# A change to a kernel

A Trainium2 kernel in raw Bass. Each change is traced through the code before it is run; then its result is given, and at the end why.

## The inputs

From the reference program:

~~~python
kernel_name = 'mk_adj_preln_d2_adj_r2_d8d229'
~~~

The reference program's inputs, by name, type and shape:

~~~text
x: float32 [3327, 256]
adj: float32 [3327, 3327]
L0_gnn_W: float32 [256, 256]
L0_gnn_b: float32 [256]
L1_gnn_W1: float32 [256, 64]
L1_gnn_W2: float32 [64, 64]
L1_gnn_W3: float32 [256, 64]
L1_gnn_U1: float32 [2, 256, 256]
L1_gnn_U2: float32 [2, 256, 256]
L1_gnn_U3: float32 [2, 256, 256]
L1_gnn_gamma: float32 [256]
L1_gnn_beta: float32 [256]
~~~

## The kernel

This version passes the check below. Parts that the changes do not touch are left out, as marked.

~~~python
import math
import numpy as np
import concourse.bass as bass
from concourse import mybir
class Idx:
    def __init__(self, g, off, base=0, unroll=2):
        self.g, self.off, self.base, self.unroll = g, off, base, unroll
        self.static = isinstance(g, int)
        self.t = unroll * g + off
        self.n = unroll * g + (off + base)
        self.slot = off % 2
        self.third = off % 3
        self.use = unroll // 2 * g + (off + base) // 2
# ... lines 14 to 18 left out
    def ring(self, per, c):
        s = per * (self.off + self.base) + c
        return s % 2, per * (self.unroll // 2) * self.g + s // 2
def gnn_program(nc, x, adj, W, b, W1, W2, W3, U1, U2, U3, gamma, beta, out):
    f32, f16, i32 = mybir.dt.float32, mybir.dt.float16, mybir.dt.int32
    ALU, ACT, AX = mybir.AluOpType, mybir.ActivationFunctionType, mybir.AxisListType
    P = 128
# ... lines 26 to 34 left out
    CW = 512
# ... lines 36 to 51 left out
    SEGMENTS = (8, 16)
    SORTED = (24, 40)
# ... lines 54 to 59 left out
    GMAX, RMAX = max(SEGMENTS), max(SORTED)
# ... lines 61 to 70 left out
    LOOKS = 3
# ... lines 72 to 81 left out
    def sb(name, shape, dt):
        return nc.alloc_sbuf_tensor(name, shape, dt)
# ... lines 84 to 144 left out
    xf_sb = [sb(f"xf_sb{u}", [P, D], f32) for u in range(2)]
    xb_sb = [sb(f"xb_sb{u}", [P, D], f32) for u in range(2)]
    xo_sb = [sb(f"xo_sb{u}", [P, D], f32) for u in range(2)]
    xk_sb = sb("xk_sb", [P, D], f32)
    zt = sb("zt", [P, 6, P], f32)
    y_sb = [sb(f"y_sb{u}", [P, D], f32) for u in range(2)]
    qs = [sb(f"qs{u}", [P, P], f32) for u in range(2)]
    qo = sb("qo", [DA, P], f32)
    negmax = [sb(f"negmax{u}", [P, 1], f32) for u in range(3)]
    points = [sb(f"points{u}", [P, 2, KMAX], f32) for u in range(3)]
    thr = [v[:, 0, :] for v in points]
    mass = [v[:, 1, :] for v in points]
    targets = [sb(f"target{u}", [P, 1], f32) for u in range(3)]
    nucleus_pad = sb("nucleus_pad", [P, 1], f32)
    factor = sb("factor", [P, 1], f32)
    least = sb("least", [P, 2, KMAX], f32)
    most = sb("most", [P, 2, KMAX], f32)
    ends = sb("ends", [P, 4], f32)
    lo_t, hi_t, lo_m, hi_m = (ends[:, n:n + 1] for n in range(4))
    lows, highs = ends[:, 1:3], ends[:, 0:4:3]
    lower, upper = ends[:, 0:4:2], ends[:, 1:4:2]
    cur = sb("cur", [P, 2], f32)
    is_lower = sb("is_lower", [P, 1], i32)
    is_upper = sb("is_upper", [P, 1], i32)
    frac = sb("frac", [P, 4], f32)
    ones8 = sb("ones8", [P, 8], f32)
    ties = sb("ties", [P, 1], f32)
    flaw = sb("flaw", [P, 1], f32)
    top8 = sb("top8", [P, 8], f32)
    take8 = sb("take8", [P, 8], f32)
    run9 = sb("run9", [P, 9], f32)
    run8 = sb("run8", [P, 8], f32)
    took = sb("took", [P, 1], f32)
    left_max = sb("left_max", [P, 1], f32)
    below_sum = sb("below_sum", [P, 1], f32)
    rough_t = [sb(f"rough_t{u}", [P, max(ROUGH)], f32) for u in range(3)]
    minus_t = [sb(f"minus_t{u}", [P, MOST], f32) for u in range(3)]
# ... lines 182 to 187 stand in the diff
    small = junk_v[:, :].bitcast(f32)
    widths = (8 * GMAX,) * 5 + (RMAX, RMAX + 1, RMAX, RMAX, GMAX, 2 * NL)
    starts = [sum(widths[:k]) for k in range(len(widths))]
    ones_r, cand, rest, same, rank, top, run, taken, left, full, peaks = (small[:, a:a + w] for a, w in zip(starts, widths))
    pairs = [nc.alloc_psum_tensor(f"banks{2 * i}", [P, 2 * CW], f32) for i in range(4)]
    bank = [pairs[i // 2][:, i % 2 * CW:(i % 2 + 1) * CW] for i in range(8)]
    pt_ps = [pairs[1], pairs[0]]
    def key_tiles(s, t, n):
        h = t // HT
        c = (s * HT + t - h * HT) * P
        return keys[h * DA:(h + 1) * DA, c:c + n * P]
    def bank16(i):
        return bank[i].bitcast(f16)
    class Chain:
        def __init__(self, eng, name, base=0):
            self.eng, self.sem, self.base, self.count = eng, sem(name), base, 0
        def link(self, ins, hold=False):
            self.count += 1
            ins.then_inc(self.sem, 1)
            self.eng.wait_ge(self.sem, self.base + self.count)
            if hold:
                nc.vector.memset(tick[:, 0:1], 0.0)
        def add(self, ins):
            self.count += 1
            ins.then_inc(self.sem, 1)
        def wait(self):
            self.eng.wait_ge(self.sem, self.base + self.count)
        def all_done(self):
            self.eng.wait_ge(self.sem, self.base + self.count)
            nc.vector.memset(tick[:, 0:1], 0.0)
    def inverse_deviation(dve, call, name, base, scale, t0, t1):
        ch = Chain(dve, name, base=base)
        ts = slice(t0, t1)
        ch.link(nc.vector.tensor_scalar(ve[:, ts], mv[:, ts, 1], EPS, None, ALU.add))
        dve.sem_inc(sem("ln_var"), 1)
        dve.wait_ge(sem("ln_sqrt"), call + 1)
        ch.link(nc.vector.reciprocal(sd[:, ts], sd[:, ts]))
        ch.link(nc.vector.tensor_tensor(lt[:, ts], sd[:, ts], sd[:, ts], ALU.mult))
        ch.link(nc.vector.tensor_tensor(lt[:, ts], lt[:, ts], ve[:, ts], ALU.mult))
        ch.link(nc.vector.tensor_scalar(lt[:, ts], lt[:, ts], -0.5 * scale, 1.5 * scale, ALU.mult, ALU.add))
# ... lines 228 to 230 left out
        ch = inverse_deviation(dve, call, "ln_chain", 7 * call, scale, t0, t1)
# ... lines 232 to 236 left out
    def degrees(dve):
        ch = Chain(dve, "mid_chain")
        dve.wait_ge(sem("consts"), 2)
        dve.wait_ge(sem("colsum"), T + 1)
        ch.link(nc.vector.tensor_tensor(colsum[:, T - 1:T], colsum[:, T - 1:T], padone[:, :], ALU.add))
        ch.link(nc.vector.reciprocal(rdeg[:, :, 0], colsum[:, :]))
        ch.link(nc.vector.tensor_scalar(lt[:, :], colsum[:, :], 1.0, 1e-12, ALU.add, ALU.max))
        ch.link(nc.vector.reciprocal(cinv[:, :, 0], lt[:, :]))
        ch.link(nc.vector.tensor_scalar(lt[:, :], rowsum[:, :, 0], 1.0, 1e-12, ALU.add, ALU.max))
        ch.link(nc.vector.reciprocal(rinv[:, :, 0], lt[:, :]))
        ch.link(nc.vector.tensor_tensor(lt[:, :], lt[:, :], cinv[:, :, 0], ALU.mult))
        ch.link(nc.vector.tensor_reduce(ratio[:, :], lt[:, :], AX.X, ALU.max))
        nc.vector.tensor_scalar(ratio[:, :], ratio[:, :], 1.0, None, ALU.max).then_inc(sem("ratio"), 1)
    def residuals(dve, t0, t1):
        dve.wait_ge(sem("hw_done"), t1)
        for t in range(t0, t1):
            nc.vector.scalar_tensor_tensor(out=x_all[:, t, :], in0=xa[:, t, :], scalar=rdeg[:, t, :],
                                           in1=x_all[:, t, :], op0=ALU.mult, op1=ALU.add).then_inc(sem("x1"), 1)
# ... lines 255 to 265 left out
    def sweep(eng, first, loop_from, groups, last, body, base=0, unroll=2):
# ... lines 267 to 288 left out
    with nc.Block() as block:
# ... lines 290 to 341 left out
        def _(act):
            layernorm_sqrt(act, 0, 0, XH)
            act.wait_ge(sem("w1t_psum"), 1)
            nc.scalar.activation(w1t_sb[:, :, :].rearrange("p k c -> p (k c)"), bank[4][0:DA, 0:KD * P], ACT.Copy).then_inc(sem("w1t"), 1)
            act.wait_ge(sem("wq_psum"), 1)
            nc.scalar.activation(wqk_sb[:, :, 0:DA], bank[5][:, 0:KD * DA].rearrange("p (k c) -> p k c", c=DA), ACT.Copy).then_inc(sem("wq"), 1)
            act.wait_ge(sem("adj_pad"), 2)
            def body(i):
# ... lines 350 to 360 left out
                if k.inside(T):
                    act.wait_ge(sem("aggT_psum"), k.n + 1)
                    nc.scalar.activation(zt[:, 0:KD, :], bank[4][:, 0:KD * P].rearrange("p (k c) -> p k c", c=P), ACT.Copy,
                                         scale=1.0 / SCALE).then_inc(sem("aggT"), 1)
                if i.inside(T):
                    act.wait_ge(sem2("agg_psum")[i.slot], i.use + 1)
                    act.wait_ge(sem2("agg_sum")[i.slot], i.use)
                    nc.scalar.activation(t256[i.slot][:, 0, :], bank[2 + i.slot][:, D:2 * D], ACT.Copy)\
# ... lines 369 to 387 left out
        def _(dve):
# ... lines 389 to 410 left out
            def column_sums(j):
# ... lines 412 to 414 left out
                nc.vector.tensor_reduce(cs_tmp[:, :], at[j.slot][:, :, 0:cols], AX.X, ALU.add).then_inc(sem("cs_tmp"), 1)
                dve.wait_ge(sem("cs_tmp"), j.n + 1)
                nc.vector.tensor_tensor(colsum[:, :], colsum[:, :], cs_tmp[:, :], ALU.add).then_inc(sem("colsum"), 1)
            def body(i):
# ... lines 419 to 424 left out
                if i.inside(T):
                    dve.wait_ge(sem2("agg_lo")[i.slot], i.use + 1)
                    dve.wait_ge(sem2("agg_used")[i.slot], i.use)
                    nc.vector.tensor_tensor(xf_sb[i.slot][:, :], bank[2 + i.slot][:, 0:D], t256[i.slot][:, 0, :], ALU.add)\
                        .then_inc(sem2("agg_sum")[i.slot], 1)
                k = i + -1
                if k.inside(T):
                    dve.wait_ge(sem("hw_psum"), k.n + 1)
                    nc.vector.scalar_tensor_tensor(out=xa[:, k.t, :], in0=b_bc, scalar=rowsum[:, k.t, :],
                                                   in1=bank[5][:, 0:D], op0=ALU.mult, op1=ALU.add).then_inc(sem("hw_done"), 1)
# ... lines 435 to 439 left out
            for q in range(0, len(DVE_SPLIT), 2):
                two = [(u, DVE_SPLIT[q + u]) for u in range(2) if q + u < len(DVE_SPLIT)]
                for u, t in two:
                    ch.add(nc.vector.tensor_scalar(xf_sb[u][:, :], x_all[:, t, :], ly[:, t, :], lb[:, t, :], ALU.mult, ALU.add))
                ch.wait()
                for u, t in two:
                    ch.add(nc.vector.tensor_scalar(parts[:, t, 0:D], xf_sb[u][:, :], 0.0, None, ALU.max))
# ... lines 447 to 453 left out
        def _(pe):
# ... lines 455 to 457 left out
            for k in range(KD):
                last = nc.tensor.transpose(bank[4][0:DA, k * P:(k + 1) * P], w1_sb[:, k, :], ident[:, :])
            last.then_inc(sem("w1t_psum"), 1)
            pe.wait_ge(sem("w1t"), 1)
            for k in range(KD):
                last = nc.tensor.matmul(bank[5][:, k * DA:(k + 1) * DA], w1t_sb[:, k, :], w2_sb, start=True, stop=True)
            last.then_inc(sem("wq_psum"), 1)
            pe.wait_ge(sem("wq"), 1)
            def body(i):
# ... lines 467 to 477 left out
                if k.inside(T):
                    pe.wait_ge(sem2("agg_sum")[k.slot], k.use + 1)
                    for c in range(KD):
                        last = nc.tensor.transpose(bank[4][:, c * P:(c + 1) * P], xf_sb[k.slot][:, c * P:(c + 1) * P], ident[:, :])
                    last.then_inc(sem("aggT_psum"), 1)
                if i.inside(T):
                    pe.wait_ge(sem2("at_ready")[i.slot], NH * (i.use + 1))
                    pe.wait_ge(sem2("agg_sum")[i.slot], i.use)
                    for t in range(T):
# ... lines 487 to 491 left out
                        last = nc.tensor.matmul(bank[2 + i.slot][:, :], at[i.slot][:, t, :], parts[:, t, :],
                                                start=(t == 0), stop=(t == T - 1))
                    last.then_inc(sem2("agg_psum")[i.slot], 1)
                if k.inside(T):
                    pe.wait_ge(sem("aggT"), k.n + 1)
                    pe.sem_inc(sem2("agg_used")[k.slot], 1)
                    pe.wait_ge(sem("hw_done"), k.n)
                    for c in range(KD):
                        last = nc.tensor.matmul(bank[5][:, 0:D], zt[:, c, :], w_sb[:, c, :], start=(c == 0), stop=(c == KD - 1))
# ... lines 501 to 503 left out
    with nc.Block() as block:
# ... lines 505 to 524 left out
        def _(dve):
# ... lines 526 to 536 left out
            for g, (t0, n) in enumerate(GROUPS):
# ... lines 538 to 544 left out
                nc.vector.tensor_copy(q4[g % 2][:, 0:n * P], bank[4 + g % 2][0:DA, 0:n * P]).then_inc(sem("q_out"), 1)
                nc.vector.tensor_copy(key_tiles(0, t0, n), bank[4 + g % 2][DA:2 * DA, 0:n * P]).then_inc(sem("k_out"), 1)
# ... lines 547 to 554 left out
        def _(act):
            layernorm_sqrt(act, 2, 0, HT)
            act.wait_ge(sem("ln_ready"), 3)
            def turned(g):
# ... lines 559 to 562 left out
                for c in range(KD):
                    nc.scalar.activation(xT[g % 2][:, c, 0:n], bank[2 * (g % 2) + c][:, 0:n], ACT.Copy).then_inc(sem("XT"), 1)
# ... lines 565 to 577 left out
        def _(pe):
            def turn(g):
# ... lines 580 to 583 left out
                for c in range(KD):
                    for t in range(n):
                        last = nc.tensor.transpose(bank[2 * (g % 2) + c][:, t * P:(t + 1) * P], xa[:, t0 + t, c * P:(c + 1) * P], ident[:, :])
                last.then_inc(sem("XT_psum"), 1)
            turn(0)
            for g, (t0, n) in enumerate(GROUPS):
# ... lines 590 to 595 left out
                for c in range(KD):
                    last = nc.tensor.matmul(bank[4 + g % 2][:, 0:n * P], wqk_sb[:, c, :], xT[g % 2][:, c, 0:n * P],
                                            start=(c == 0), stop=(c == KD - 1))
                last.then_inc(sem("qk_psum"), 1)
    def diffusion_step(s):
        first = s == 0
        AB, EARLY, SUB = ACT_BISECTIONS[s], EARLY_BISECTIONS[s], ROUGH[s]
        G, R = SEGMENTS[s], SORTED[s]
        def S(name):
            return sem(f"step_{name}")
# ... lines 606 to 612 left out
        def after(eng, name, i, per=1, more=0):
            if not i.static or i.n > 0:
                eng.wait_ge(S(name), per * i.n + more)
        z_sb = xk_sb[:, :]
        POOL_SEGMENTS = 5
        LOW = POOL_SEGMENTS * ((N + 1) // G)
        nxt = Idx(0, 0, T, 6)
        with nc.Block() as block:
            @block.sync
            def _(sp):
                def body(i):
                    j, k = i + 1, i + -1
                    if j.inside(T):
                        after(sp, "sx_psum", j + -1)
                        sp.dma_start(at[j.slot][:, :, :].rearrange("p t c -> p (t c)"), adjT_d[dyn(j)])\
                            .then_inc(S2("at_loaded")[j.slot], 16)
                    for ahead in ((2, 3) if i.static and i.t == -2 else (3,)):
                        m = i + ahead
                        if first and T <= m.t < T + 2:
                            after(sp, "negmax", m + -1)
# ... lines 633 to 635 left out
                        if m.inside(T) and m.t >= 2:
                            after(sp, "negmax", m + -1)
# ... lines 638 to 690 left out
            def _(pool):
                if first:
                    for v in pb:
                        nc.gpsimd.memset(v[:, N:NP], 0.0).then_inc(S("p_pad"), 1)
                def add_z(k):
                    pool.wait_ge(S("z_copy"), k.t + 1)
                    pool.wait_ge(S2("y_loaded")[k.slot], 16 * (k.use_here + 1))
                    nc.gpsimd.tensor_tensor(y_sb[k.slot][:, :], z_sb, y_sb[k.slot][:, :], ALU.add).then_inc(S("y_sum"), 1)
                def goal(j):
                    u = j.third
                    pool.wait_ge(S("exp"), j.n + 1)
                    share = nucleus_pad[:, :] if j.t == T - 1 else NUCLEUS
                    nc.gpsimd.tensor_scalar(targets[u][:, :], mass[u][:, 0:1], share, None, ALU.mult)
                    ch.link(nc.gpsimd.tensor_scalar(over[u][:, 5:6], mass[u][:, 0:1], (NUCLEUS - 1.0) * WSUB / N, None, ALU.mult))
                def level(j, e):
                    if not j.inside(T) or e >= LEVELS[s][j.t]:
                        return
                    u, last, f = j.third, e == LEVELS[s][j.t] - 1, e - SUB
                    if e == 0:
                        goal(j)
                    o, g = over[u], f + 1
                    t = rough_t[u][:, e:e + 1] if f < 0 else thr[u][:, 2 + f:3 + f]
                    up, down = math.exp(MOVES[s][e]), math.exp(-MOVES[s][e])
                    pool.wait_ge(S3("sums")[u], levels_before(s, j.t) + e + 1)
                    ch.link(nc.gpsimd.tensor_scalar(o[:, 2:3], o[:, 1:2], float(WSUB if f < 0 else N), t, ALU.add, ALU.mult))
                    if f < 0:
                        m, enough = o[:, 3:4], o[:, 5:6]
                        ch.link(nc.gpsimd.tensor_scalar(m, o[:, 2:3], -0.5, o[:, 0:1], ALU.mult, ALU.add))
                    else:
                        m, enough = mass[u][:, 2 + f:3 + f], targets[u][:, :]
                        ch.link(nc.gpsimd.tensor_scalar(m, o[:, 2:3], 0.5, o[:, 0:1], ALU.mult, ALU.add))
                    if g < BISECTIONS[s]:
                        ch.link(nc.gpsimd.tensor_scalar(o[:, 4:5], m, enough, up - down, ALU.is_ge, ALU.mult))
                        if g < 0:
                            ch.link(nc.gpsimd.tensor_scalar(rough_t[u][:, e + 1:e + 2], o[:, 4:5], down, t, ALU.add, ALU.mult))
                        else:
                            ch.link(nc.gpsimd.tensor_scalar(thr[u][:, 2 + g:3 + g], o[:, 4:5], down, t, ALU.add, ALU.mult))
                            if not last:
                                ch.link(nc.gpsimd.tensor_scalar(minus_t[u][:, g:g + 1], thr[u][:, 2 + g:3 + g], -1.0, None, ALU.mult))
# ... lines 730 to 735 stand in the diff
                    j, k, m = i + 1, i + -1, i + 2
                    if not first:
                        level(j, EARLY)
                        if (i + -2).inside(T):
                            add_z(i + -2)
                    if i.inside(T):
                        pool.wait_ge(S2("at_loaded")[i.slot], 16 * (i.use + 1))
                        nc.gpsimd.tensor_tensor(at[i.slot][:, i.t, :], at[i.slot][:, i.t, :], ident16[:, :], ALU.add)\
                            .then_inc(S2("st_ready")[i.slot], 1)
                    for e in range(EARLY if first else EARLY + 1, SUB + ACT_BISECTIONS[s] - 1):
                        level(j, e)
# ... lines 747 to 752 stand in the diff
                    level(j, SUB + ACT_BISECTIONS[s] - 1)
                    if first and k.inside(T):
                        pool.wait_ge(S2("xfb")[k.slot], 2 * (k.use + 1))
                        pool.wait_ge(S2("fb_stored")[1 - k.slot], 16 * (k + 1).use)
                        ch.add(nc.gpsimd.tensor_copy(fb_sb[:, 0:D], xf_sb[k.slot][:, :]))
                        ch.link(nc.gpsimd.tensor_scalar(xk_sb[:, :], xb_sb[k.slot][:, :], kappa[:, :], None, ALU.mult))
                        ch.link(nc.gpsimd.tensor_copy(fb_sb[:, D:2 * D], xk_sb[:, :]))
                        nc.gpsimd.tensor_tensor(fb_sb[:, 2 * D:3 * D], xf_sb[k.slot][:, :], fb_sb[:, 0:D], ALU.subtract)\
                            .then_inc(S2("fb_lo")[k.slot], 1)
                        nc.gpsimd.tensor_tensor(fb_sb[:, 3 * D:4 * D], xk_sb[:, :], fb_sb[:, D:2 * D], ALU.subtract)\
                            .then_inc(S2("fb_lo")[k.slot], 1)
                    if not first:
                        level(m, 1)
                        level(m, 2)
                step_sweep(pool, body)
                if not first:
                    pool.wait_ge(sem("scale_in"), 32)
                    pool.wait_ge(sem("x1_in"), 16)
                    for t in range(T):
                        nc.gpsimd.tensor_tensor(x1_in[:, t, :], x1_in[:, t, :], beta_bc, ALU.add).then_inc(sem("x1_beta"), 1)
            @block.scalar
            def _(act):
                act.wait_ge(S("search_consts"), 1)
                STEPS = ((), (0, 1), (), (2, 3), (), (4, 5)) if first else ((), (4, 5), (6, 7), (8, 9), (), (11,))
                relus = Chain(act, "step_relu_sum", base=sum(sum(LEVELS[q]) for q in range(s)))
                signs = {}
                def exponentials(j):
                    u = j.third
                    p = pb[u][:, 0:N]
                    act.wait_ge(S("negmax"), j.n + 1)
                    nc.scalar.activation(p, p, ACT.Exp, bias=negmax[u][:, :], accum_out=mass[u][:, 0:1]).then_inc(S("exp"), 1)
                def sums(j, n):
                    e, second = n // 2, n % 2
                    if e >= LEVELS[s][j.t]:
                        return
                    u = j.third
                    w = WSUB if e < SUB else N
# ... lines 790 to 806 left out
                def body(i):
                    j, k, m = i + 1, i + -1, i + 2
                    def own_turned(k):
                        act.wait_ge(S("xoT_psum"), k.n + 1)
                        nc.scalar.activation(zt[:, 4:6, :].rearrange("p k c -> p (k c)"), bank[4][:, D:2 * D], ACT.Copy).then_inc(S("xoT"), 1)
                    def queries_keys(q):
                        act.wait_ge(S("z_psum"), q.n + 1)
                        act.wait_ge(S("qo_stored"), 16 * q.n)
                        nc.scalar.activation(qo[:, :], bank[7][0:DA, D:D + P], ACT.Copy)
                        nc.scalar.activation(key_tiles(1, q.t, 1), bank[7][DA:2 * DA, D:D + P], ACT.Copy)\
                            .then_inc(S("qk_done"), 1)
                    for c, (t0, n) in enumerate(TCH):
# ... lines 819 to 825 left out
                        if not first and c == 1 and (k + -1).inside(T):
# ... lines 827 to 830 left out
                            nc.scalar.activation(z_sb, bank[7][:, 0:D], ACT.Copy).then_inc(S("z_copy"), 1)
# ... lines 832 to 834 left out
                    if k.inside(T):
# ... lines 836 to 839 left out
                        nc.scalar.activation(xo_sb[k.slot][:, :], bank[4][:, 0:D], ACT.Copy, scale=rkept[k.slot][:, :])\
# ... lines 841 to 852 left out
                    if k.inside(T):
                        act.wait_ge(S("fbT_psum"), k.n + 1)
                        act.wait_ge(S("z_psum"), k.n)
                        nc.scalar.activation(zt[:, 0:4, :].rearrange("p k c -> p (k c)"), bank[7][:, :], ACT.Copy,
# ... lines 857 to 872 left out
                    if i.inside(T):
                        act.wait_ge(S("sx_psum"), i.n + 1)
                        if first:
                            for n, sc in enumerate((rinv, cinv)):
                                nc.scalar.activation(t256[i.slot][:, n, :], bank[5][:, D:2 * D], ACT.Copy, scale=sc[:, i.t, :])\
                                    .then_inc(S2("sx_lo")[i.slot], 1)
                        else:
                            for n, (dst, sc) in enumerate(((xf_sb, rinv_s), (xb_sb, cinv_r))):
                                nc.scalar.activation(dst[i.slot][:, :], bank[5][:, n * D:(n + 1) * D], ACT.Copy, scale=sc[:, i.t, :])\
# ... lines 882 to 888 left out
            def _(dve):
                K = 2 + BISECTIONS[s]
                W8 = (N + 1) // G
                if first:
                    nc.vector.memset(ones8[:, :], 1.0)
# ... lines 894 to 900 left out
                    nc.vector.tensor_scalar(nucleus_pad[:, :], padone[:, :], 0.5 / N - NUCLEUS, NUCLEUS, ALU.mult, ALU.add)
# ... lines 902 to 904 left out
                def search(i):
# ... lines 906 to 908 left out
                    if first and i.t == 0:
                        dve.wait_ge(S("exp"), i.n + 1)
                        Chain(dve, "step_goal").link(nc.vector.tensor_scalar(tg, ms[:, 0:1], NUCLEUS, None, ALU.mult))
                        dve.sem_inc(S("p_ready"), 1)
# ... lines 913 to 917 left out
                    for e in range(AB, BISECTIONS[s]):
# ... lines 919 to 924 left out
                        if e < BISECTIONS[s] - 1:
# ... lines 926 to 928 left out
                            ch.link(nc.vector.scalar_tensor_tensor(out=th[:, 3 + e:4 + e], in0=factor[:, :], scalar=down,
                                                                   in1=th[:, 2 + e:3 + e], op0=ALU.add, op1=ALU.mult))
# ... lines 931 to 933 left out
                    def bracket(K):
                        t, m = th[:, 0:K], ms[:, 0:K]
                        nc.vector.tensor_scalar(least[:, 0, 0:K], m, tg, BIG, ALU.is_ge, ALU.mult)
                        nc.vector.tensor_scalar(least[:, 1, 0:K], m, tg, BIG, ALU.is_lt, ALU.mult)
                        nc.vector.scalar_tensor_tensor(out=most[:, 0, 0:K], in0=m, scalar=tg, in1=t, op0=ALU.is_ge, op1=ALU.mult)
                        ch.link(nc.vector.scalar_tensor_tensor(out=most[:, 1, 0:K], in0=m, scalar=tg, in1=m, op0=ALU.is_lt, op1=ALU.mult))
                        nc.vector.tensor_reduce(highs, most[:, :, 0:K], AX.X, ALU.max)
                        ch.link(nc.vector.tensor_tensor(least[:, :, 0:K], least[:, :, 0:K], points[i.third][:, :, 0:K], ALU.max))
                        ch.link(nc.vector.tensor_reduce(lows, least[:, :, 0:K], AX.X, ALU.min))
                    def towards(to, aim):
                        nc.vector.tensor_tensor(frac[:, 0:1], lo_m, hi_m, ALU.subtract)
                        nc.vector.tensor_tensor(frac[:, 2:3], hi_t, lo_t, ALU.subtract)
                        ch.link(nc.vector.scalar_tensor_tensor(out=frac[:, 1:2], in0=hi_t, scalar=-aim, in1=tg, op0=ALU.mult, op1=ALU.add))
# ... lines 947 to 952 left out
                    if first:
                        spread(i + -1)
                    for v in range(VERIFIED[s]):
                        towards(cur[:, 0:1], AIM[s])
                        ch.link(nc.vector.scalar_tensor_tensor(out=below[:, 0:N], in0=p, scalar=cur[:, 0:1], in1=p,
                                                               op0=ALU.is_ge, op1=ALU.mult, accum_out=cur[:, 1:2]))
                        nc.vector.tensor_scalar(is_lower[:, :], cur[:, 1:2], tg, None, ALU.is_ge)
                        ch.link(nc.vector.tensor_scalar(is_upper[:, :], cur[:, 1:2], tg, None, ALU.is_lt), hold=True)
                        nc.vector.copy_predicated(lower, is_lower[:, :].to_broadcast([P, 2]), cur[:, :])
                        ch.link(nc.vector.copy_predicated(upper, is_upper[:, :].to_broadcast([P, 2]), cur[:, :]))
                    towards(cur[:, 0:1], CUT_AIM[s])
                    cut = cur[:, 0:1]
                    ch.link(nc.vector.scalar_tensor_tensor(out=below[:, 0:N], in0=p, scalar=cut, in1=p,
                                                           op0=ALU.is_lt, op1=ALU.mult, accum_out=below_sum[:, :]))
                    ch.link(nc.vector.tensor_tensor(run[:, 0:1], ms[:, 0:1], below_sum[:, :], ALU.subtract), hold=True)
                    for g in range(G):
                        ch.add(nc.vector.max(cand[:, 8 * g:8 * g + 8], below[:, g * W8:(g + 1) * W8]))
                    ch.all_done()
                    take_logits(i + 2, 0, 2)
                    if first:
                        add_z(i + -2)
                    pool_of = cand
                    for r in range(R // 8):
                        ch.link(nc.vector.max(top[:, 8 * r:8 * r + 8], pool_of[:, 0:8 * G]), hold=True)
                        if r < R // 8 - 1:
                            ch.link(nc.vector.match_replace(rest[:, 0:8 * G], top[:, 8 * r:8 * r + 8], pool_of[:, 0:8 * G], 0.0), hold=True)
                        pool_of = rest
                        if r == 1:
                            take_logits(i + 2, 2, NL)
                            if not first:
                                add_z(i + -2)
                    C, q = 8 * G, cand[:, 0:8 * G]
                    by_segment = [v[:, 0:C].rearrange("p (g e) -> p g e", e=8)[:, :, 7] for v in (cand, same, rank)]
                    if first:
                        nc.vector.tensor_reduce(flaw[:, :], by_segment[0], AX.X, ALU.max)
                    ch.link(nc.vector.tensor_tensor_scan(run[:, 1:R + 1], ones_r[:, 0:R], top[:, 0:R], run[:, 0:1], ALU.mult, ALU.add))
                    nc.vector.scalar_tensor_tensor(out=taken[:, 0:R], in0=run[:, 0:R], scalar=tg, in1=top[:, 0:R],
# ... lines 990 to 1001 stand in the diff
                        ch.link(tied)
                        ch.link(nc.vector.tensor_scalar(flaw[:, :], flaw[:, :], left_max[:, :], none[:, :], ALU.is_gt, ALU.max))
# ... lines 1004 to 1032 stand in the diff
                                ch.add(removed)
                        answer(i, 1)
                        ch.all_done()
                        ch.add(nc.vector.tensor_tensor(p[:, LOW:N], p[:, LOW:N], below[:, LOW:N], ALU.subtract))
                        dve.wait_ge(S("low_sub"), i.t + 1)
                    links.setdefault(s, ch.count)
                    assert ch.count == links[s], (ch.count, links[s])
                    return ch
                def take(ch, tg):
                    ch.link(nc.vector.tensor_tensor_scan(run9[:, 1:9], ones8[:, :], top8[:, :], run9[:, 0:1], ALU.mult, ALU.add))
                    ch.link(nc.vector.scalar_tensor_tensor(out=take8[:, :], in0=run9[:, 0:8], scalar=tg, in1=top8[:, :],
                                                           op0=ALU.is_lt, op1=ALU.mult, accum_out=took[:, :]))
                def add_taken(ch):
                    ch.link(nc.vector.tensor_tensor(run9[:, 0:1], run9[:, 0:1], took[:, :], ALU.add))
                def remove(ch):
                    ch.link(nc.vector.match_replace(below[:, :], take8[:, :], below[:, :], 0.0), hold=True)
                def is_unsettled(ch, tg):
# ... lines 1050 to 1056 stand in the diff
                    return dve.value_load(any_un[0:1, n - 1:n].bitcast(i32))
                def spread(i):
                    if not first or not i.inside(T):
                        return
                    dve.wait_ge(S2("sx_lo")[i.slot], 2 * (i.use + 1))
                    dve.wait_ge(S2("fb_lo")[i.slot], 2 * i.use)
                    after(dve, "fbT_psum", i + -1)
                    for n, (dst, sc) in enumerate(((xf_sb, rinv), (xb_sb, cinv))):
                        nc.vector.scalar_tensor_tensor(out=dst[i.slot][:, :], in0=bank[5][:, 0:D],
                                                       scalar=sc[:, i.t, :], in1=t256[i.slot][:, n, :],
                                                       op0=ALU.mult, op1=ALU.add).then_inc(S2("xfb")[i.slot], 1)
                def add_z(k):
                    if not k.inside(T):
                        return
                    if first:
                        dve.wait_ge(S("z_psum"), k.n + 1)
                        dve.wait_ge(S("qk_done"), k.n + 1)
                        dve.wait_ge(S2("y_stored")[k.slot], 16 * k.use)
                        nc.vector.tensor_tensor(y_sb[k.slot][:, :], bank[7][:, 0:D], xa[:, k.t, :], ALU.add).then_inc(S2("y_done")[k.slot], 1)
                    else:
                        dve.wait_ge(S("y_sum"), k.t + 1)
                        nc.vector.bn_stats(stats[:, k.t, :], y_sb[k.slot][:, :]).then_inc(S2("y_done")[k.slot], 1)
                def take_logits(j, c0, c1):
                    if not j.inside(T):
                        return
                    mine = peaks[:, j.slot * NL:(j.slot + 1) * NL]
                    after(dve, "negmax", j + -1)
                    halves_of_p = pb[j.third].rearrange("p (h c) -> p h c", h=2)
                    for c in range(c0, c1):
                        q, h, n, w = TAKES[c]
                        a = LCH[q][0]
                        halves_of_bank = pt_ps[q % 2][:, :].rearrange("p (h c) -> p h c", h=2)
                        dve.wait_ge(S("logits_psum"), NM * j.n + 2 * q + h + n)
                        nc.vector.tensor_scalar(halves_of_p[:, h:h + n, a:a + w], halves_of_bank[:, h:h + n, 0:w], 1.0, -3.0e38,
                                                ALU.mult, ALU.max, accum_out=mine[:, c:c + 1]).then_inc(S("logits_free"), 1)
                    if c1 < NL:
                        return
                    dve.wait_ge(S("logits_free"), NL * (j.n + 1))
                    nc.vector.tensor_reduce(negmax[j.third][:, :], mine, AX.X, ALU.max, negate=True).then_inc(S("negmax"), 1)
# ... lines 1096 to 1101 left out
                def settle(i, ch):
                    p, d, tg = pb[i.third][:, 0:N], below[:, 0:N], targets[i.third][:, :]
                    with dve.If(look(i, 1) > 0):
# ... lines 1105 to 1107 left out
                        c2.link(nc.vector.scalar_tensor_tensor(out=d, in0=p, scalar=hi_t, in1=p,
                                                               op0=ALU.is_lt, op1=ALU.mult, accum_out=below_sum[:, :]))
                        c2.link(nc.vector.tensor_tensor(run9[:, 0:1], mass[i.third][:, 0:1], below_sum[:, :], ALU.subtract), hold=True)
                        with dve.Fori(0, FEW_ROUNDS) as g:
                            a_round(Chain(dve, "step_settle_2", base=TAKE * FEW_ROUNDS * i.n + TAKE * g), tg)
                        dve.sem_inc(S("unsettled"), 1)
                        answer(i, 2)
                        with dve.If(look(i, 2) > 0):
                            with dve.Fori(0, MORE_ROUNDS) as g:
                                a_round(Chain(dve, "step_settle_3", base=TAKE * MORE_ROUNDS * i.n + TAKE * g), tg)
                            dve.sem_inc(S("unsettled"), 1)
# ... lines 1119 to 1122 left out
                            with dve.Else():
                                dve.sem_inc(S("settle_4"), TAKE * ALL_ROUNDS)
                        with dve.Else():
                            dve.sem_inc(S("any_un"), 1)
                            dve.sem_inc(S("settle_3"), TAKE * MORE_ROUNDS)
                            dve.sem_inc(S("settle_4"), TAKE * ALL_ROUNDS)
                            dve.sem_inc(S("unsettled"), 1)
                        c2.link(nc.vector.tensor_tensor(p, p, d, ALU.subtract), hold=True)
                        c2.link(nc.vector.reciprocal(rkept[i.slot][:, :], run9[:, 0:1]), hold=True)
                        assert c2.count == 5, c2.count
                    with dve.Else():
                        dve.sem_inc(S("any_un"), 2)
                        dve.sem_inc(S("settle_1"), 5)
                        dve.sem_inc(S("settle_2"), TAKE * FEW_ROUNDS)
                        dve.sem_inc(S("settle_3"), TAKE * MORE_ROUNDS)
                        dve.sem_inc(S("settle_4"), TAKE * ALL_ROUNDS)
                        dve.sem_inc(S("unsettled"), 2)
                    dve.sem_inc(S("masked"), 1)
                def finish(t0, t1):
                    ch = Chain(dve, "aggregate", base=t0)
                    for t in range(t0, t1):
                        ch.add(nc.vector.bn_aggr(mv[:, t, :], stats[:, t, :]))
# ... lines 1145 to 1147 left out
                    for h, (u0, n) in enumerate(OUT_GROUPS if t0 == 0 else [(t0, t1 - t0)]):
# ... lines 1149 to 1156 left out
                        for t in range(u0, u0 + n):
                            nc.vector.scalar_tensor_tensor(out=yall[:, t, :], in0=yall[:, t, :], scalar=ly[:, t, :], in1=x1_in[:, t, :],
                                                           op0=ALU.mult, op1=ALU.add).then_inc(sem("out_done"), 1)
                def coarse_search(j):
# ... lines 1161 to 1165 left out
                    for e in range(ROUGH[1]):
                        up, down = math.exp(MOVES[1][e]), math.exp(-MOVES[1][e])
                        to = t[:, e + 1:e + 2] if e < ROUGH[1] - 1 else thr[j.third][:, 2:3]
                        ch.link(nc.vector.scalar_tensor_tensor(out=below[:, 0:WSUB], in0=p, scalar=t[:, e:e + 1], in1=p,
                                                               op0=ALU.is_lt, op1=ALU.mult, accum_out=below_sum[:, :]))
                        ch.link(nc.vector.tensor_scalar(factor[:, :], below_sum[:, :], lim, up - down, ALU.is_le, ALU.mult))
                        ch.link(nc.vector.scalar_tensor_tensor(out=to, in0=factor[:, :], scalar=down, in1=t[:, e:e + 1],
                                                               op0=ALU.add, op1=ALU.mult))
                    dve.sem_inc(S("p_ready"), 1)
# ... lines 1175 to 1188 left out
                        for u in range(2):
                            dve.wait_ge(S2("y_done")[u], T - 1)
                        finish(0, T - 2)
                step_sweep(dve, body)
                if not first:
                    for u in range(2):
                        dve.wait_ge(S2("y_done")[u], T)
                    finish(T - 2, T)
            @block.tensor
            def _(pe):
                def logits(j, first_pair, end):
                    pe.wait_ge(S2("q_loaded")[j.slot], 32 * (j.use + 1))
                    before, k = j + -1, j + -3
                    for c, (c0, w) in list(enumerate(LCH))[first_pair:end]:
                        if c >= 2:
                            pe.wait_ge(S("logits_free"), NL * j.n + c - 1)
                        else:
                            if before.inside(T):
                                pe.wait_ge(S("logits_free"), NL * before.n + (3, NL)[c])
                            if k.inside(T):
                                sl, use = k.ring(NT, NT - 2 + c)
                                pe.wait_ge(S2("pt")[sl], use + 1)
                        for h in range(2):
                            r = slice(h * DA, (h + 1) * DA)
                            nc.tensor.matmul(pt_ps[c % 2][:, h * CW:h * CW + w], qs[j.slot][r, :], keys[r, s * HW + c0:s * HW + c0 + w],
                                             start=True, stop=True).then_inc(S("logits_psum"), 1)
                def logits_ahead(c):
                    last, (c0, w) = Idx(0, T - 1, 0, 6), LCH[c]
                    pe.wait_ge(S2("q_loaded")[nxt.slot], 32 * (nxt.use + 1))
                    pe.wait_ge(S("qk_done"), T if c == len(LCH) - 1 else T - 1)
                    pe.wait_ge(S("logits_free"), NL * T + max(0, c - 1))
                    if c < 2:
                        sl, use = last.ring(NT, NT - 2 + c)
                        pe.wait_ge(S2("pt")[sl], use + 1)
                    for h in range(2):
                        r = slice(h * DA, (h + 1) * DA)
                        nc.tensor.matmul(pt_ps[c % 2][:, h * CW:h * CW + w], qs[nxt.slot][r, :], keys[r, HW + c0:HW + c0 + w],
# ... lines 1226 to 1233 stand in the diff
                    for c in range(KD):
                        last = nc.tensor.transpose(bank[4][:, D + c * P:D + (c + 1) * P], xo_sb[k.slot][:, c * P:(c + 1) * P], ident[:, :])
                    last.then_inc(S("xoT_psum"), 1)
                def times_u(q0, q1):
                    for q in range(q0, q1):
                        last = nc.tensor.matmul(bank[7][:, 0:D], zt[:, q, :], u_sb[:, q // KD, q % KD, :], start=(q == 0), stop=(q == 5))
                    return last
                def rest_of_z(k):
                    pe.wait_ge(S("xoT"), k.n + 1)
                    last = times_u(4, 6)
                    if first:
                        for c in range(KD):
                            last = nc.tensor.matmul(bank[7][:, D:D + P], wqk_sb[:, c, :], zt[:, 4 + c, :], start=(c == 0), stop=(c == KD - 1))
                    last.then_inc(S("z_psum"), 1)
                def body(i):
                    k, m = i + -1, i + 2
                    if first and not k.inside(T) and (k + -1).inside(T):
                        rest_of_z(k + -1)
                    if k.inside(T):
                        p = pb[k.third]
                        count_flags(k, 1)
                        count_flags(k, 2)
                        pe.wait_ge(S("masked"), k.n + 1)
                        pe.wait_ge(S("search"), links[s] * (k.t + 1) + sum(links[q] for q in range(s)) * T)
                        pe.wait_ge(S("p_pad"), 3)
                        def transposes(c):
                            t0, n = TCH[c]
                            sl, use = k.ring(NT, c)
                            pe.wait_ge(S2("pt")[sl], use)
                            if c < 2 and i.inside(T + -1):
                                pe.wait_ge(S("logits_free"), NL * (i + 1).n + (3, NL)[c])
                            for t in range(n):
                                last = nc.tensor.transpose(pt_ps[sl][:, t * P:(t + 1) * P], p[:, (t0 + t) * P:(t0 + t + 1) * P], ident[:, :])
                            last.then_inc(S2("pt_psum")[sl], 1)
                        def product(c):
                            t0, n = TCH[c]
                            sl, use = k.ring(NT, c)
                            pe.wait_ge(S2("pt")[sl], use + 1)
                            for t in range(n):
                                last = nc.tensor.matmul(bank[4][:, 0:D], pt[sl][:, t * P:(t + 1) * P], xa[:, t0 + t, :],
# ... lines 1274 to 1294 left out
                    if k.inside(T):
# ... lines 1296 to 1302 left out
                        for n, src in enumerate((xf_sb, xb_sb)):
                            for c in range(KD):
                                q = n * KD + c
                                last = nc.tensor.transpose(bank[7][:, q * P:(q + 1) * P], src[k.slot][:, c * P:(c + 1) * P], ident[:, :])
# ... lines 1307 to 1309 left out
                    if i.inside(T):
# ... lines 1311 to 1315 left out
                        for n in range(PARTS):
                            if n == 1 and k.inside(T):
                                turn_own(k)
                            for t in range(T):
# ... lines 1320 to 1322 left out
                                last = nc.tensor.matmul(bank[5][:, :], at[i.slot][:, t, :], mov, start=(n == 0 and t == 0),
# ... lines 1324 to 1356 left out
~~~

## The check

Each version is built for the chip and then run in the instruction-level simulator with its race detector on. The run must end, and the outputs must be finite and agree with the reference within bounds. A version can fail by a data race, a semaphore race, a deadlock, NaN or inf, wrong values, a read of memory that it has not written, or a refusal by the build. The simulator fills memory that was never written with NaN and refuses most reads of bytes that still belong to an earlier tile.

## Change 1, to the kernel above

~~~diff
--- before.py
+++ after.py
@@ -182,6 +182,7 @@
     over = [sb(f"over{u}", [P, 8], f32) for u in range(3)]
     unsettled = sb("unsettled", [P, 1], f32)
     none = sb("none", [P, 1], f32)
+    signs_of = sb("signs_of", [P, GMAX + 2], f32)
     any_un = sb("any_un", [P, LOOKS], f32)
     tick = sb("tick", [1, 1 + LOOKS], f32)
     rkept = [sb(f"rkept{u}", [P, 1], f32) for u in range(2)]
@@ -730,6 +731,17 @@
                     pool.sem_inc(S3("point")[u], 1)
                     if last:
                         pool.sem_inc(S("p_ready"), 1)
+                def flags(i):
+                    by_segment = [v[:, 0:8 * G].rearrange("p (g e) -> p g e", e=8)[:, :, 7] for v in (cand, same, rank)]
+                    pool.wait_ge(S("ranked"), i.t + 1)
+                    after(pool, "any_psum", i, per=LOOKS)
+                    ch.add(nc.gpsimd.tensor_scalar(signs_of[:, G:G + 1], took[:, :], 0.0, None, ALU.is_le))
+                    ch.add(nc.gpsimd.tensor_scalar(signs_of[:, G + 1:G + 2], left_max[:, :], 0.0, None, ALU.is_le))
+                    ch.add(nc.gpsimd.tensor_scalar(signs_of[:, 0:G], by_segment[2], ties[:, :], None, ALU.is_lt))
+                    ch.link(nc.gpsimd.tensor_scalar(full[:, 0:G], by_segment[0], left_max[:, :], None, ALU.is_gt))
+                    ch.link(nc.gpsimd.tensor_tensor(signs_of[:, 0:G], signs_of[:, 0:G], by_segment[1], ALU.mult))
+                    ch.link(nc.gpsimd.tensor_tensor(signs_of[:, 0:G], signs_of[:, 0:G], full[:, 0:G], ALU.max))
+                    pool.sem_inc(S("unsettled"), 1)
                 pool.wait_ge(S("search_consts"), 1)
                 ch = Chain(pool, f"step_levels_{s}")
                 def body(i):
@@ -747,6 +759,7 @@
                     if not first:
                         level(m, 0)
                         if i.inside(T):
+                            flags(i)
                             p = pb[i.third]
                             pool.wait_ge(S("low_removed"), i.t + 1)
                             nc.gpsimd.tensor_tensor(p[:, 0:LOW], p[:, 0:LOW], below[:, 0:LOW], ALU.subtract).then_inc(S("low_sub"), 1)
@@ -990,12 +1003,14 @@
                                                    op0=ALU.is_lt, op1=ALU.mult, accum_out=took[:, :])
                     ch.link(nc.vector.scalar_tensor_tensor(out=left[:, 0:R], in0=run[:, 0:R], scalar=tg, in1=top[:, 0:R],
                                                            op0=ALU.is_ge, op1=ALU.mult))
-                    nc.vector.tensor_scalar(none[:, :], took[:, :], 0.0, None, ALU.is_le)
+                    if first:
+                        nc.vector.tensor_scalar(none[:, :], took[:, :], 0.0, None, ALU.is_le)
                     nc.vector.tensor_tensor(run9[:, 0:1], run[:, 0:1], took[:, :], ALU.add)
                     ch.link(nc.vector.tensor_reduce(left_max[:, :], left[:, 0:R], AX.X, ALU.max))
                     dve.wait_ge(S2("xo")[i.slot], i.use)
                     nc.vector.reciprocal(rkept[i.slot][:, :], run9[:, 0:1])
-                    nc.vector.tensor_scalar(none[:, :], left_max[:, :], 0.0, none[:, :], ALU.is_le, ALU.max)
+                    if first:
+                        nc.vector.tensor_scalar(none[:, :], left_max[:, :], 0.0, none[:, :], ALU.is_le, ALU.max)
                     tied = nc.vector.scalar_tensor_tensor(out=rest[:, 0:R], in0=taken[:, 0:R], scalar=left_max[:, :], in1=ones_r[:, 0:R],
                                                           op0=ALU.is_equal, op1=ALU.mult, accum_out=ties[:, :])
                     if first:
@@ -1004,29 +1019,23 @@
                     else:
                         ch.link(nc.vector.tensor_scalar(same[:, 0:C], q, left_max[:, :], None, ALU.is_equal))
                         ch.link(nc.vector.tensor_tensor_scan(rank[:, 0:C], ones_r[:, 0:C], same[:, 0:C], 0.0, ALU.mult, ALU.add))
-                        nc.vector.scalar_tensor_tensor(out=full[:, 0:G], in0=by_segment[2], scalar=ties[:, :], in1=by_segment[1],
-                                                       op0=ALU.is_lt, op1=ALU.mult)
+                        dve.sem_inc(S("ranked"), 1)
                         ch.link(nc.vector.scalar_tensor_tensor(out=rest[:, 0:C], in0=rank[:, 0:C], scalar=ties[:, :], in1=same[:, 0:C],
                                                                op0=ALU.is_le, op1=ALU.mult))
-                        nc.vector.scalar_tensor_tensor(out=full[:, 0:G], in0=by_segment[0], scalar=left_max[:, :], in1=full[:, 0:G],
-                                                       op0=ALU.is_gt, op1=ALU.max)
-                        ch.link(nc.vector.scalar_tensor_tensor(out=same[:, 0:C], in0=q, scalar=left_max[:, :], in1=rest[:, 0:C],
+                        ch.link(nc.vector.scalar_tensor_tensor(out=rest[:, 0:C], in0=q, scalar=left_max[:, :], in1=rest[:, 0:C],
                                                                op0=ALU.is_gt, op1=ALU.max))
-                        nc.vector.tensor_reduce(flaw[:, :], full[:, 0:G], AX.X, ALU.max)
-                        ch.link(nc.vector.tensor_tensor(rank[:, 0:C], same[:, 0:C], q, ALU.mult))
-                    after(dve, "any_psum", i, per=LOOKS)
+                        ch.link(nc.vector.tensor_tensor(rest[:, 0:C], rest[:, 0:C], q, ALU.mult), hold=True)
                     if first:
+                        after(dve, "any_psum", i, per=LOOKS)
                         ch.link(nc.vector.tensor_tensor(unsettled[:, :], flaw[:, :], ties[:, :], ALU.max))
-                    else:
-                        ch.link(nc.vector.tensor_tensor(unsettled[:, :], none[:, :], flaw[:, :], ALU.max), hold=True)
-                    dve.sem_inc(S("unsettled"), 1)
+                        dve.sem_inc(S("unsettled"), 1)
                     if first:
                         ch.add(nc.vector.scalar_tensor_tensor(out=p, in0=p, scalar=left_max[:, :], in1=p, op0=ALU.is_gt, op1=ALU.mult))
                         answer(i, 1)
                     else:
                         for g in range(G):
                             d = below[:, g * W8:(g + 1) * W8]
-                            removed = nc.vector.match_replace(d, rank[:, 8 * g:8 * g + 8], d, 0.0)
+                            removed = nc.vector.match_replace(d, rest[:, 8 * g:8 * g + 8], d, 0.0)
                             if g == POOL_SEGMENTS - 1:
                                 removed.then_inc(S("low_removed"), 1)
                             else:
@@ -1050,7 +1059,10 @@
                     ch.link(nc.vector.tensor_scalar(unsettled[:, :], run9[:, 0:1], tg, None, ALU.is_lt), hold=True)
                 def answer(i, n):
                     dve.wait_ge(S("any_psum"), LOOKS * i.n + n)
-                    nc.vector.tensor_copy(any_un[0:1, n - 1:n], bank[0][0:1, n - 1:n]).then_inc(S("any_un"), 1)
+                    if n == 1 and not first:
+                        nc.vector.tensor_reduce(any_un[0:1, 0:1], bank[0][0:1, LOOKS:LOOKS + G + 2], AX.X, ALU.max).then_inc(S("any_un"), 1)
+                    else:
+                        nc.vector.tensor_copy(any_un[0:1, n - 1:n], bank[0][0:1, n - 1:n]).then_inc(S("any_un"), 1)
                 def look(i, n):
                     dve.wait_ge(S("any_un"), LOOKS * i.n + n)
                     nc.vector.memset(tick[:, n:n + 1], 0.0)
@@ -1226,8 +1238,12 @@
                                          start=True, stop=True).then_inc(S("logits_psum"), 1)
                 def count_flags(i, n):
                     pe.wait_ge(S("unsettled"), LOOKS * i.n + n + 1)
-                    nc.tensor.matmul(bank[0][0:1, n:n + 1], unsettled[:, :], ones8[:, 0:1], start=True, stop=True)\
-                        .then_inc(S("any_psum"), 1)
+                    if n == 0 and not first:
+                        nc.tensor.matmul(bank[0][0:1, LOOKS:LOOKS + G + 2], ones8[:, 0:1], signs_of[:, :], start=True, stop=True)\
+                            .then_inc(S("any_psum"), 1)
+                    else:
+                        nc.tensor.matmul(bank[0][0:1, n:n + 1], unsettled[:, :], ones8[:, 0:1], start=True, stop=True)\
+                            .then_inc(S("any_psum"), 1)
                 def turn_own(k):
                     pe.wait_ge(S2("xo")[k.slot], k.use + 1)
                     pe.wait_ge(S("xoT"), k.n)
~~~

### Trace

1. The diff, hunk by hunk.
 - Hunk 1: new SBUF tensor `signs_of` [128, GMAX+2] = [128, 18] f32, 72 bytes per partition.
 - Hunk 2: new Pool function `flags(i)`. It waits on `ranked` and `any_psum`, reads `took`, `left_max`, `ties`, `cand`, `same`, `rank`, writes `signs_of` and `full`, and increments `unsettled`.
 - Hunk 3: `flags(i)` is called in the second step, ahead of the `low_removed` wait.
 - Hunk 4: the two `none` writes on the Vector engine become first-step only.
 - Hunk 5: second step. The Vector engine signals `ranked`; the `full`/`flaw`/`unsettled` work leaves it; the removal list goes into `rest` instead of `same` and `rank`; the `any_psum` wait becomes first-step only.
 - Hunk 6: `answer(i, 1)` in the second step reduces `bank[0][0:1, 3:21]`.
 - Hunk 7: `count_flags(i, 0)` in the second step multiplies `ones8[:, 0:1]` by `signs_of` into those columns.

2. Shapes. In the second step G = SEGMENTS[1] = 16 and LOOKS = 3, so G + 2 = 18. The output `bank[0][0:1, LOOKS:LOOKS + G + 2]` is columns 3 to 20. The stationary operand is [128, 1] and the moving one [128, 18], which gives [1, 18]. Columns 1 and 2 stay for the later looks. All 18 columns of `signs_of` are written: `0:G` by the segment flags, G and G+1 by the two tests. C = 8*16 = 128, and `rest` is 8*GMAX = 128 wide, so `rest[:, 8 * g:8 * g + 8]` reaches column 128 at g = 15 and fits.

3. Operand rules. The Pool operands `took`, `left_max`, `ties`, `signs_of` are `sb` tensors, and `cand`, `same`, `rank`, `full` are views of `junk_v`. No Pool operand lies in PSUM, which the Trainium skill's PSUM page forbids to that engine. The reduce of `bank[0]` is on the Vector engine, with one PSUM input of f32.

4. Does Pool read finished data? `ch.link(... rank ...)` waits for the rank scan, then comes `dve.sem_inc(S("ranked"), 1)`. The increment is a sequencer instruction, but the wait in front of it covers the scan's completion. `left_max` and `same` are linked. `took` is not, yet a linked write of `left` follows it. `tied`, which produces `ties`, carries no increment in this branch; two linked Vector instructions follow it on a strict FIFO engine, each awaited before `ranked` rises. `cand` was closed by `ch.all_done()`. These are settled.

5. Can the Vector engine overwrite those bytes while Pool reads? After `ranked` it now writes only `rest`, `below`, `any_un` and `tick` up to `answer(i, 1)`. The old code wrote `same` and `rank` here; redirecting them to `rest` matters, since Pool still reads both. `answer` waits `any_psum` >= 3n+1, which comes from the matmul, which waits `unsettled` >= 3n+1, which Pool adds after its last link. So `settle`, whose `take` writes `took`, and the next search come after Pool. That chain closes the overwrite question.

6. Inside `flags`: three `ch.add`, then a link on `full`. The link waits base plus the total count, so all four are complete when `signs_of[:, 0:G]` is multiplied by `by_segment[1]`. The multiply is linked, the max is linked, then `unsettled` rises. Each Pool core also works on its own partitions here.

7. Is `signs_of` rewritten while a matmul reads it? `after(pool, "any_psum", i, per=LOOKS)` waits for 3n. At tile 0 of the second step n = T, so it waits 3T, all first-step looks. At a middle tile n it waits for the three looks of tile n-1, the first of which read `signs_of`. The last tile follows the same arithmetic.

8. The Vector engine lost its own `any_psum` wait. What did it guard? The write of `unsettled` against `count_flags(i-1, 2)`. In the second step `unsettled` is now first written inside `settle(i)`, after `any_psum` >= 3n+1, which exceeds 3n. Covered.

9. Is `unsettled`, now raised by Pool and the Vector engine, a semaphore race? Per tile Pool adds 1 and `settle` adds 2 in every branch. Pool's increment for tile i follows `ranked` of tile i. The old search waited for every look of tile i-1 at this place, so `settle(i-1)` had to precede it. The two increments of `settle(i)` follow `answer(i, 1)`, which needs Pool's increment to have been consumed. The order is total: Pool, two from the Vector engine, Pool.

10. Is there a cycle? Pool reaches `flags(i)` after `level(j, e)`, `add_z(i-2)`, the `at_loaded` wait and `level(m, 0)`. The last needs `sums` of tile i+2, which need `negmax` of i+2; `take_logits(i + 2, 2, NL)` runs in search i at r == 1, before `ranked`. `add_z(i-2)` on Pool also precedes `flags`, so the Vector engine's `y_sum` wait is served. The new edge is from these Pool items to `count_flags(i, 0)`. A cycle would need one of them to rest on that matmul or on work behind it. `take_logits` of i+2 already precedes the flag, so those logits must be issued before it. The exact place of `count_flags(i, 0)` and of ScalarE's `sums(m, ...)` is in left-out lines; the printed lines show no cycle.

11. Bank 0 is shared with `pt_ps[1]` (`pairs[0]`). Do columns 3 to 20 clobber live logits where column 0 did not? Logits chunks start at column 0 of the pair and transposes at `t * P` from 0, so whoever owned column 0 owned its neighbours. The logits readers come before `ranked` on the Vector queue, and TensorE writes only after Pool's relay. Transposes of that tile come after `masked`. Bank access remains ordered.

12. Values. Old flag: max of `none` and max over segments of max(cand_last > left_max, (rank_last < ties)*same_last). New: the same 0/1 terms, summed over partitions per column, then the max across columns; it is positive under the same condition. The bitcast to i32 of a positive float is positive. The removal list is the same product with `q`, done in place in `rest` at matching addresses with a wait between; `hold=True` now stands on the product before `match_replace`.

13. Counts. The second step has one link fewer, in every tile alike. `links.setdefault(s, ch.count)` takes the count from the code, and TensorE uses `links[s]`. How the chain base is formed for the first tile is left out. `flaw` and `none` are not read by printed second-step lines any more.

14. No fault was found. The riskiest new access is Pool's read of `same`, `rank` and `took` beside a running Vector engine; the wait in `answer`, `dve.wait_ge(S("any_psum"), LOOKS * i.n + n)`, closes it. What remains is the unseen position of `count_flags(i, 0)` for a cycle. The forecast is a pass.

Verdict before the run: it passes the check (chance of passing: 83 in 100).

### Result

The version was refused by the build.

~~~text
AssertionError: tensor_tensor on nc.gpsimd: max with in0 dt.float32, in1 dt.float32 and out dt.float32 has no Pool-engine datapath: with a floating-point out the Pool engine runs only pow, or add, subtract and mult on floating-point inputs (neuron-cc: NCC_IBIR766 "the Pool engine only supports pow/add/subtract/mult for float TensorTensor", or NCC_IXCG966 / NCC_IXCG083 when in0 is a 32- or 64-bit integer); use nc.vector.tensor_tensor
  line 780, in _: step_sweep(pool, body)
  line 613, in step_sweep: body(Idx(0, i, s * T, 6))
  line 762, in body: flags(i)
  line 743, in flags: ch.link(nc.gpsimd.tensor_tensor(signs_of[:, 0:G], signs_of[:, 0:G], full[:, 0:G], ALU.max))
~~~

## Trying a fix

The build stops at line 743 in `flags`, reached from `flags(i)` at line 762: `nc.gpsimd.tensor_tensor(signs_of[:, 0:G], signs_of[:, 0:G], full[:, 0:G], ALU.max)`. All three operands are float32, and the message allows the Pool engine only pow, add, subtract and mult there. The old max ran as op1 of a Vector instruction; hunk 2 moved it to Pool. The preceding `tensor_tensor` uses `ALU.mult`, which is allowed, and the other printed Pool `tensor_tensor` calls use add or subtract. A repair must keep the flag positive exactly when either term is set. Both terms are 0 or 1, so their sum is 0, 1 or 2 and is zero only when both are zero. `ALU.add` supplies that and keeps the work on Pool, whereas moving the max back to the Vector engine would undo the purpose and need another handoff.

~~~diff
--- before.py
+++ after.py
@@ -741,5 +741,5 @@
                     ch.link(nc.gpsimd.tensor_scalar(full[:, 0:G], by_segment[0], left_max[:, :], None, ALU.is_gt))
                     ch.link(nc.gpsimd.tensor_tensor(signs_of[:, 0:G], signs_of[:, 0:G], by_segment[1], ALU.mult))
-                    ch.link(nc.gpsimd.tensor_tensor(signs_of[:, 0:G], signs_of[:, 0:G], full[:, 0:G], ALU.max))
+                    ch.link(nc.gpsimd.tensor_tensor(signs_of[:, 0:G], signs_of[:, 0:G], full[:, 0:G], ALU.add))
                     pool.sem_inc(S("unsettled"), 1)
                 pool.wait_ge(S("search_consts"), 1)
~~~

Add is among the operations that the message allows. `count_flags` sums nonnegative values over 128 partitions, so a column reaches at most 256, exact in fp32, and `settle` tests only whether the maximum is above zero. Link counts and memory are unchanged. The build stopped before any simulation, so a later fault may show: a wait cycle through the unprinted place of `count_flags(i, 0)`, or a race on the views that Pool now reads. A pass is more likely. Chance of passing: 82 in 100.

The patched version passed the check.

The run confirms that the build accepts `ALU.add` there and that the check passes; it was not run on a chip. The patch cures the fault for the check and gives up no overlap and no part of the change. The try's "their sum is 0, 1 or 2" is false: `same` marks equality with `left_max`, `full` a value above it, so the sum is 0 or 1, and a column reaches at most 128.

## Why change 1 failed

The deciding rule comes from the build's message: with a floating-point output, the operator of a Pool `tensor_tensor` must be on a short list, and max is not on it. Before the change this maximum was the `op1` of a `scalar_tensor_tensor` on `nc.vector`, so the Pool list did not apply to it.

On a chip. The build refuses this version, so no program exists and nothing reaches a chip.

The trace in hindsight. Step 3, "Operand rules", is where the trace failed. It checked that the Pool operands lie outside PSUM and that the reduce of `bank[0]` is on the Vector engine, and went no further. Step 6 then walked past the `max` link and looked only at its ordering.

A warning stood in the printed code. The printed Pool `tensor_tensor` calls of the passing kernel use `ALU.add` or `ALU.subtract`; `ALU.is_ge` appears on Pool in `tensor_scalar` only. The added `ALU.max` had no precedent in that instruction, and neither had `ALU.mult`, so each needed its own check. The exact list is printed only in the message.

Step 12's account of the values holds, and its positivity argument is also what lets the sum in the patched version stand in for the maximum. Step 14 ranked Pool's reads beside the Vector engine as the chief risk and never weighed the operator.

To carry over. When elementwise work moves from the Vector engine to Pool, check each instruction's operator and dtypes against what Pool runs, besides where the operands lie: by the message, a float `tensor_tensor` there takes pow, add, subtract or mult, and not max.
